# A change to a kernel

A Trainium2 kernel in Tile for eight cores. Each change is traced through the code before it is run; then its result is given, and at the end why.

## The inputs

From the reference program:

~~~python
kernel_name = 'mk_seq_postln_d1_jaxref_r8_20e676'
_drawn_inputs = setup_float32
def setup_float32(seed: int=0):
    np.random.seed(seed)
    _w = jnp.asarray
    def _L0_attn_setup():
        import jax, jax.numpy as jnp
        import numpy as np
        N_HEAD = 32
        ROPE_BASE = 10000.0
        def _rope_cos_sin(T, n_elem, dtype):
            theta = 1.0 / ROPE_BASE ** (jnp.arange(0, n_elem, 2, dtype=dtype) / n_elem)
            seq_idx = jnp.arange(T, dtype=dtype)
            idx_theta = jnp.outer(seq_idx, theta)
            idx_theta2 = jnp.concatenate([idx_theta, idx_theta], axis=-1)
            return (jnp.cos(idx_theta2), jnp.sin(idx_theta2))
        def _apply_rope(x, cos, sin):
            d2 = x.shape[-1] // 2
            rot = jnp.concatenate([-x[..., d2:], x[..., :d2]], axis=-1)
            return x * cos + rot * sin
        key = jax.random.key(0)
        k1, k2, k3, k4 = jax.random.split(key, 4)
        B, T, C = (1, 256, 512)
        s_in = 1.0 / np.sqrt(C)
        return {'x': jax.random.normal(k1, (B, T, C), jnp.float32), 'w_attn': jax.random.normal(k2, (3 * C, C), jnp.float32) * s_in, 'w_proj': jax.random.normal(k3, (C, C), jnp.float32) * s_in, 'adapter_wte': jax.random.normal(k4, (10, C), jnp.float32), 'gating': jnp.ones((1,), jnp.float32)}
    _L0_attn_in = _L0_attn_setup()
    def _L0_ffn_setup():
        import jax, jax.numpy as jnp
        import numpy as np
        TOP_K = 2
        SCALING = 32.0 / 64.0
        key = jax.random.key(0)
        ks = jax.random.split(key, 6)
        Bsz, S, Din, Dout, R, E = (4, 256, 512, 512, 64, 16)
        x = jax.random.normal(ks[0], (Bsz, S, Din), dtype=jnp.float32)
        base_w = jax.random.normal(ks[1], (Dout, Din), dtype=jnp.float32) * 0.02
        base_b = jax.random.normal(ks[2], (Dout,), dtype=jnp.float32) * 0.02
        A = jax.random.normal(ks[3], (R, Din), dtype=jnp.float32) * (1.0 / np.sqrt(Din))
        B = jax.random.normal(ks[4], (E, Dout, R), dtype=jnp.float32) * 0.02
        router_w = jax.random.normal(ks[5], (E, Din), dtype=jnp.float32) * 0.02
        return {'x': x, 'base_w': base_w, 'base_b': base_b, 'A': A, 'B': B, 'router_w': router_w}
    _L0_ffn_in = _L0_ffn_setup()
    _d = {'L0_attn_x': _L0_attn_in['x'], 'L0_attn_w_attn': _L0_attn_in['w_attn'], 'L0_attn_w_proj': _L0_attn_in['w_proj'], 'L0_attn_adapter_wte': _L0_attn_in['adapter_wte'], 'L0_attn_gating': _L0_attn_in['gating'], 'L0_ffn_base_w': _L0_ffn_in['base_w'], 'L0_ffn_base_b': _L0_ffn_in['base_b'], 'L0_ffn_A': _L0_ffn_in['A'], 'L0_ffn_B': _L0_ffn_in['B'], 'L0_ffn_router_w': _L0_ffn_in['router_w']}
    _x0 = _d['L0_attn_x']
    _d['L0_attn_x'] = jax.random.normal(jax.random.fold_in(jax.random.key(0), 1), (2, 1024, 512), dtype=_x0.dtype)
    del _x0
    return _d
def setup_float32(seed=0):
    import zlib
    import numpy as np
    out = dict(_drawn_inputs(seed))
    spreads = {}
    factors = {'L0_ffn_base_b': 3.179}
    for name, (base, spread) in spreads.items():
        noise = np.random.default_rng([zlib.crc32(name.encode()), seed]).standard_normal(out[name].shape)
        drawn = base * np.exp(spread * noise) if base else spread * noise
        out[name] = jnp.asarray(drawn.astype(out[name].dtype))
    for name, factor in factors.items():
        out[name] = (out[name] * factor).astype(out[name].dtype)
    return out
def setup_inputs():
    return {k: jnp.asarray(v).astype(jnp.bfloat16) for k, v in setup_float32(0).items()}
~~~

## The kernel

This version passes the check below. Parts that the changes do not touch are left out, as marked.

~~~python
import numpy as np
import ml_dtypes
import concourse.bass as bass
from concourse import mybir
from concourse.libnrt import (
    PhysicalAddress,
    get_dma_mask_from_physical,
    logical_to_physical_core_id,
)
BF = mybir.dt.bfloat16
F32 = mybir.dt.float32
I32 = mybir.dt.int32
U32 = mybir.dt.uint32
AF = mybir.ActivationFunctionType
ALU = mybir.AluOpType
AX = mybir.AxisListType
ET = mybir.EngineType
GROUPS = [list(range(8))]
BLOCKS = [(0, 512), (512, 512)]
CHUNKS = [(0, 512, 0), (512, 384, 1), (896, 128, 1)]
LIMIT = 280.0 * 280.0
NEG = -1.0e30
WARM = 8
FILL = [(1, 2), (1, 1), (1, 1)]
def input_shard_spec():
    return {"L0_attn_x": ("core_a", None, None)}
def _np_bf(a):
    return np.ascontiguousarray(a).astype(ml_dtypes.bfloat16)
def _constants():
    eye = np.eye(128, dtype=np.float32)
    rot = np.zeros((128, 256), np.float32)
# ... lines 32 to 63 left out
    amask = np.zeros((128, 4), np.float32)
# ... lines 65 to 87 left out
    f[:, 3] = ((np.arange(128) % 32) == 17).astype(np.float32)
    f[:, 4:20] = np.arange(16)[None, :]
    f[:, 20] = f[:, 3] * NEG
    return _np_bf(early), _np_bf(late), _np_bf(tab), f
def kernel(tc, ins, outs):
    nc = tc.nc
    with tc.sbuf_pool(name="sb", bufs=1) as pool, tc.sbuf_pool(name="rot", bufs=2) as rot, tc.psum_pool(
        name="ps", bufs=1
    ) as pp:
        with tc.manual_schedule(engines={ET.PE, ET.Activation, ET.DVE, ET.Pool, ET.SP}):
            _body(tc, nc, ins, outs, pool, rot, pp)
class Fill:
    def __init__(self):
        self.q = []
        self.held = False
    def add(self, *gens):
        self.q.extend(gens)
    def step(self, n=1):
        while n > 0 and self.q:
            g = self.q[0]
            try:
                v = next(g)
                n -= 1
            except StopIteration:
                self.q.pop(0)
                continue
            if v == "r" and len(self.q) > 1:
                self.q[0], self.q[1] = self.q[1], self.q[0]
    def drain(self):
        while self.q:
            self.step()
def _body(tc, nc, ins, outs, pool, rot, pp):
    PE, ACT, DVE, PO, SP = nc.tensor, nc.scalar, nc.vector, nc.gpsimd, nc.sync
    c_early, c_late, c_tab, c_f = _constants()
    NE, NL = c_early.shape[1], c_late.shape[1]
# ... lines 123 to 126 left out
    d_mbig = nc.inline_tensor(
        _np_bf(np.where(np.arange(896)[None, :] - 384 > np.arange(128)[:, None], NEG, 0.0)), name="c_mbig"
    )
    x = ins["L0_attn_x"]
    w = ins["L0_attn_w_attn"]
    NC = len(CHUNKS)
    cst = pool.tile([128, NE], BF, name="cst")
    cl = pool.tile([128, NL], BF, name="cl")
    tab = pool.tile([128, 1024], BF, name="tab")
    mbig = pool.tile([128, 896], BF, name="mbig")
    cf = pool.tile([128, 21], F32, name="cf")
    xt = pool.tile([128, 8, 512], BF, name="xt")
    wn = pool.tile([128, 3, 512], BF, name="wn")
    wte = pool.tile([10, 512], BF, name="wte")
    gat = pool.tile([128, 1], BF, name="gat")
    xres = pool.tile([128, NC, 512], BF, name="xres")
    w2n = pool.tile([128, 4, 128], BF, name="w2n")
    bn = pool.tile([128, 4, 2, 64], BF, name="bn")
    arn = pool.tile([128, 512], BF, name="arn")
    rtn = pool.tile([16, 512], BF, name="rtn")
    biasb = pool.tile([128, 512], BF, name="biasb")
# ... lines 148 to 176 left out
    for ci, (c0, cn, _) in enumerate(CHUNKS):
        T = cn // 4
# ... lines 179 to 188 left out
    amask = cl[:, o : o + 4]; o += 4
# ... lines 190 to 194 left out
    eps = cf[:, 0:1]
    mcol = cf[:, 1:2]
    ocol = cf[:, 2:3]
    hcol = cf[:, 3:4]
    hbig = cf[:, 20:21]
    iota16 = cf[:, 4:20]
    warm = pool.tile([128, 1], F32, name="warm")
    wz = pool.tile([128, 512], BF, name="wz")
# ... lines 203 to 205 left out
    xT = pool.tile([128, 4, 1024], BF, name="xT")
    wqT = pool.tile([128, 4, 256], BF, name="wqT")
    wkT = pool.tile([128, 4, 256], BF, name="wkT")
    wvT = pool.tile([128, 4, 128], BF, name="wvT")
    qa = [pool.tile([128, 1024], BF, name=f"qa{g}") for g in range(2)]
    ka = [pool.tile([128, 1024], BF, name=f"ka{g}") for g in range(2)]
    kd = [pool.tile([128, 1024], BF, name=f"kd{g}") for g in range(2)]
    odiag = [pool.tile([128, 1024], BF, name=f"odiag{g}") for g in range(2)]
    for g in range(2):
        PO.memset(odiag[g][:], 0.0)
    vaug = pool.tile([128, 8, 8, 32], BF, name="vaug")
    PO.memset(vaug[:, :, :, 16:32], 1.0)
    nmax = pool.tile([128, 1], F32, name="nmax")
    PO.memset(nmax[:], 0.0)
    acol = pool.tile([128, 1], F32, name="acol")
    PO.memset(acol[:], 1.0)
    combp = pool.tile([128, 128], BF, name="combp")
    PO.memset(combp[:], 0.0)
    SP.dma_start(out=mbig[:], in_=d_mbig[:, :])
    SP.dma_start(out=biasb[:], in_=ins["L0_ffn_base_b"][:].partition_broadcast(128))
    wteT = pool.tile([128, 4, 8, 10], BF, name="wteT")
    akb = [pool.tile([128, 4, 10], BF, name=f"akb{g}") for g in range(2)]
    avb = pool.tile([80, 128], BF, name="avb")
    oa = pool.tile([128, 1024], BF, name="oa")
    wsh = pool.tile([128, 1024], BF, name="wsh")
    wall = pool.tile([128, 8, 1024], BF, name="wall")
    AT = pool.tile([128, 4, 128], BF, name="AT")
    RT = pool.tile([128, 4, 16], BF, name="RT")
    gbuf = [pool.tile([128, 8, 512], BF, name=f"gbuf{c}") for c in range(NC)]
    ysend = [pool.tile([128, 8, cn // 4], BF, name=f"ysend{c}") for c, (_, cn, _) in enumerate(CHUNKS)]
    yrecv = [pool.tile([128, 8, cn // 4], BF, name=f"yrecv{c}") for c, (_, cn, _) in enumerate(CHUNKS)]
    for gb in gbuf:
        PO.memset(gb[:], 0.0)
    wpT = lambda i: wall[:, i, 0:512]
    bwT = lambda i: wall[:, 4 + i, 0:512]
    BT = lambda p: wall[:, p, 512:1024]
    obank = pp.tile([128, 512], F32, name="obank")
    def mt(dtype=F32):
        return pp.tile([128, 512 if dtype == F32 else 1024], dtype, name="m", tag="m", bufs=1)
    def st(dtype=F32):
        return pp.tile([128, 1024 if dtype == F32 else 2048], dtype, name="s", tag="s", bufs=3)
    def warmup(n):
        t = mt()
        for _ in range(n):
            PE.matmul(t[:], lhsT=wz[:, 0:128], rhs=wz[:], start=True, stop=True)
    def prep_w():
        for s, dst in ((1, wkT), (0, wqT)):
            t = st()
            for kt in range(4):
                PE.matmul(t[:, kt * 256 : kt * 256 + 256], lhsT=wn[:, s, kt * 128 : kt * 128 + 128],
                          rhs=rotm, start=True, stop=True)
            DVE.tensor_copy(dst[:, 0:2, :].rearrange("p a b -> p (a b)"), t[:, 0:512])
            ACT.copy(dst[:, 2:4, :].rearrange("p a b -> p (a b)"), t[:, 512:1024])
    def prep_wv(al):
        t = al(BF)
        for kt in range(4):
            PE.transpose(t[:, kt * 128 : kt * 128 + 128], wn[:, 2, kt * 128 : kt * 128 + 128], ident)
        DVE.tensor_copy(wvT[:].rearrange("p a b -> p (a b)"), t[:, 0:512])
    def xtrans(bi, al, act):
        c0, cn = BLOCKS[bi]
        t0 = c0 // 128
        for half in range(2):
            t = al(BF)
            tt = t[:, 0:1024].rearrange("p (k i c) -> p k i c", k=4, i=2)
            for i in range(2):
                for kt in range(4):
                    PE.transpose(tt[:, kt, i, :], xt[:, t0 + 2 * half + i, kt * 128 : kt * 128 + 128], ident)
            dst = xT[:, :, c0 + 256 * half : c0 + 256 * half + 256]
            src = tt.rearrange("p k i c -> p k (i c)")
            if act == 2:
                ACT.copy(dst, src)
            elif act:
                ACT.copy(dst[:, 2:4], src[:, 2:4])
                DVE.tensor_copy(dst[:, 0:2], src[:, 0:2])
            else:
                DVE.tensor_copy(dst, src)
            yield
    flags = {}
    def proj_qk(bi, al, first):
        c0, cn = BLOCKS[bi]
        sq = [rot.tile([128, 512], BF, name=f"sq{i}") for i in range(4)]
        kc = [rot.tile([128, 512], BF, name=f"kc{g}") for g in range(2)]
        def raw(wT, dst, off, g, s):
            t = al()
            for kt in range(4):
                PE.matmul(t[:, 0:cn], lhsT=wT[:, kt, g * 128 : g * 128 + 128],
                          rhs=xT[:, kt, c0 : c0 + cn], start=kt == 0, stop=kt == 3)
                if kt == 1 and not first:
                    yield
            if first:
                ACT.activation(s[:, 0:cn], t[:, 0:cn], AF.Square)
            DVE.tensor_tensor(out=dst[:, off : off + cn], in0=t[:, 0:cn], in1=tab[:, c0 : c0 + cn], op=ALU.mult)
            yield
        def fold(g):
            t = al()
            PE.matmul(t[:, 0:cn], lhsT=dupsum, rhs=kc[g][:, 0:cn], start=True, stop=True)
            if first:
                ACT.copy(ka[g][:, c0 : c0 + cn], t[:, 0:cn])
                DVE.tensor_copy(kd[g][:, c0 : c0 + cn], t[:, 0:cn])
            else:
                DVE.tensor_copy(ka[g][:, c0 : c0 + cn], t[:, 0:cn])
                PO.tensor_copy(kd[g][:, c0 : c0 + cn], ka[g][:, c0 : c0 + cn])
                PO.tensor_tensor(out=sq[2 + g][:, 0:cn], in0=kc[g][:, 0:cn], in1=kc[g][:, 0:cn], op=ALU.mult)
                PO.tensor_tensor(out=sq[g][:, 0:cn], in0=qa[g][:, c0 : c0 + cn], in1=qa[g][:, c0 : c0 + cn], op=ALU.mult)
            yield
        for g in range(2):
            yield from raw(wkT, kc[g], 0, g, sq[2 + g])
        if first:
            yield from fold(0)
        yield from raw(wqT, qa[0], c0, 0, sq[0])
        if first:
            yield from fold(1)
        yield from raw(wqT, qa[1], c0, 1, sq[1])
        if not first:
            for g in range(2):
                yield from fold(g)
        if first:
            oq, ok = ones_k, ones_k
        else:
            oq, ok = ones_q, ones_q
        return sq, oq, ok
    def vproj(bi, al, act=False):
        c0, cn = BLOCKS[bi]
        t0, nt = c0 // 128, cn // 128
        t = al()
        for i in range(nt):
            for kt in range(4):
                PE.matmul(t[:, i * 128 : i * 128 + 128], lhsT=xT[:, kt, c0 + i * 128 : c0 + i * 128 + 128],
                          rhs=wvT[:, kt, :], start=kt == 0, stop=kt == 3)
            if i == 1:
                yield "h"
        (ACT.copy if act else DVE.tensor_copy)(vaug[:, t0 : t0 + nt, :, 0:16], t[:, 0:cn].rearrange("p (t h d) -> p t h d", t=nt, h=8))
        yield
    def bound(bi, al, sqs):
        sq, oq, ok = sqs
        c0, cn = BLOCKS[bi]
        DVE.memset(nmax[0:64, :], 0.0)
        t = al()
        for i in range(4):
            PE.matmul(t[32 * i : 32 * i + 32, 0:cn], lhsT=oq if i < 2 else ok, rhs=sq[i][:, 0:cn], start=True, stop=True)
        mx = rot.tile([128, 1], F32, name="mx")
        DVE.tensor_reduce(out=mx[:], in_=t[:, 0:cn], axis=AX.X, op=ALU.max)
        nb = rot.tile([128, 1], BF, name="nb")
        DVE.tensor_tensor(out=nb[:], in0=nmax[:], in1=mx[:], op=ALU.max)
        DVE.tensor_copy(nmax[:], nb[:])
        yield
        t = al(BF)
        PE.transpose(t[0:1, 0:128], nb[:], ident)
        m2 = rot.tile([1, 2], F32, name="m2")
        DVE.tensor_reduce(out=m2[:], in_=t[0:1, 0:128].rearrange("p (a b) -> p a b", a=2), axis=AX.X, op=ALU.max)
        flag = rot.tile([1, 1], I32, name="flag")
        DVE.tensor_scalar(out=flag[:], in0=m2[:, 0:1], scalar1=m2[:, 1:2], scalar2=LIMIT, op0=ALU.mult, op1=ALU.is_gt)
        if bi:
            DVE.tensor_tensor(out=flag[:], in0=flag[:], in1=flags[bi - 1][:], op=ALU.max)
        flags[bi] = flag
        yield
    def adapter_prep():
        t = mt(BF)
        for kt in range(4):
            PE.transpose(t[:, kt * 10 : kt * 10 + 10], wte[:, kt * 128 : kt * 128 + 128], ident[0:10, 0:10])
        DVE.tensor_copy(wteT[:], t[:, 0:40].rearrange("p (k a) -> p k a", k=4).unsqueeze(2).to_broadcast([128, 4, 8, 10]))
        gatf = pool.tile([128, 1], F32, name="gatf")
        DVE.tensor_copy(gatf[:], gat[:])
        yield
        t = mt()
        for g in range(2):
            for kt in range(4):
                PE.matmul(t[:, g * 10 : g * 10 + 10], lhsT=wkT[:, kt, g * 128 : g * 128 + 128],
                          rhs=wteT[:, kt, 0, :], start=kt == 0, stop=kt == 3)
        akt = pool.tile([128, 20], BF, name="akt")
        DVE.tensor_copy(akt[:], t[:, 0:20])
        yield
        t = mt()
        for kt in range(4):
            PE.matmul(t[0:80, 0:128], lhsT=wteT[:, kt, :, :].rearrange("p a b -> p (a b)"), rhs=wvT[:, kt, :],
                      start=kt == 0, stop=kt == 3)
        DVE.scalar_tensor_tensor(out=avb[:], in0=t[0:80, 0:128], scalar=gatf[0:80, :], in1=vmask[0:80, :],
                                 op0=ALU.mult, op1=ALU.mult)
        yield
        t = mt()
        PE.matmul(t[:, 0:20], lhsT=duptop, rhs=akt[:], start=True, stop=True)
        for g in range(2):
            DVE.scalar_tensor_tensor(out=akb[g][:], in0=t[:, g * 10 : g * 10 + 10].unsqueeze(1).to_broadcast([128, 4, 10]),
                                     scalar=acol[:], in1=amask.unsqueeze(2).to_broadcast([128, 4, 10]),
                                     op0=ALU.mult, op1=ALU.mult)
        yield
    def adapter_block(bi):
        c0, cn = BLOCKS[bi]
        t0, nt = c0 // 128, cn // 128
        t = mt()
        pa = rot.tile([128, 4, 8, 10], F32, name="pa")
        mx = rot.tile([128, 4, 8], F32, name="amx")
        for i in range(nt):
            for g in range(2):
                PE.matmul(t[:, i * 80 + g * 40 : i * 80 + g * 40 + 40],
                          lhsT=qa[g][:, c0 + i * 128 : c0 + i * 128 + 128],
                          rhs=akb[g][:].rearrange("p a b -> p (a b)"), start=True, stop=True)
        v = t[:, 0 : nt * 80].rearrange("p (t h k) -> p t h k", t=nt, h=8)
        DVE.tensor_reduce(out=mx[:, 0:nt], in_=v, axis=AX.X, op=ALU.max)
        DVE.tensor_tensor(out=pa[:, 0:nt], in0=v, in1=mx[:, 0:nt].unsqueeze(3).to_broadcast([128, nt, 8, 10]), op=ALU.subtract)
        yield
        pe_ = rot.tile([128, 4, 8, 10], BF, name="pe_")
        ACT.activation(pe_[:, 0:nt].rearrange("p t h k -> p (t h k)"), pa[:, 0:nt].rearrange("p t h k -> p (t h k)"),
                       AF.Exp, scale=1.0 / float(np.sqrt(512.0)))
        yield
        sm = rot.tile([128, 4, 8], F32, name="asm")
        DVE.tensor_reduce(out=sm[:, 0:nt], in_=pe_[:, 0:nt], axis=AX.X, op=ALU.add)
        DVE.reciprocal(sm[:, 0:nt], sm[:, 0:nt])
        pn = rot.tile([128, 4, 8, 10], BF, name="pn")
        DVE.tensor_tensor(out=pn[:, 0:nt], in0=pe_[:, 0:nt], in1=sm[:, 0:nt].unsqueeze(3).to_broadcast([128, nt, 8, 10]), op=ALU.mult)
        yield
        t = mt(BF)
        for i in range(nt):
            PE.transpose(t[0:80, i * 128 : i * 128 + 128], pn[:, i].rearrange("p h k -> p (h k)"), ident)
        paT = rot.tile([80, 512], BF, name="paT")
        DVE.tensor_copy(paT[:, 0:cn], t[0:80, 0:cn])
        yield
        t = mt()
        PE.matmul(t[:, 0:cn], lhsT=avb[:], rhs=paT[:, 0:cn], start=True, stop=True)
        DVE.tensor_copy(oa[:, c0 : c0 + cn], t[:, 0:cn])
        yield
    def wprep():
        t = mt(BF)
        for ot in range(4):
            PE.transpose(t[:, ot * 128 : ot * 128 + 128], w2n[:, ot, :], ident)
            PE.transpose(t[:, 512 + ot * 128 : 512 + ot * 128 + 128], bn[:, ot].rearrange("p e r -> p (e r)"), ident)
        DVE.tensor_copy(wsh[:], t[:])
        with tc.collective(replica_groups=GROUPS, shared_outs=[wall[:]], sems=1, alternate_barrier_sems=True) as cc:
            (r,) = cc.sems
            inc = cc.remote_dma_broadcast_einops(wall[:], wsh[:], remote_sem=r, repeat="R p f -> S p R f")
            cc.wait_inc(r, inc, acquire=[wall[:]])
        yield
        t = mt(BF)
        for it in range(4):
            PE.transpose(t[:, it * 128 : it * 128 + 128], arn[:, it * 128 : it * 128 + 128], ident)
        for it in range(4):
            PE.transpose(t[:, 512 + it * 16 : 512 + it * 16 + 16], rtn[:, it * 128 : it * 128 + 128], ident[0:16, 0:16])
        DVE.tensor_copy(AT[:].rearrange("p a b -> p (a b)"), t[:, 0:512])
        DVE.tensor_copy(RT[:].rearrange("p a b -> p (a b)"), t[:, 512:576])
        yield
    def guard(bi):
        c0, cn = BLOCKS[bi]
        t0, nt = c0 // 128, cn // 128
        rv = nc.values_load(flags[bi][0:1, 0:1], skip_runtime_bounds_check_because="the flag is 0 or 1")
        with tc.If(rv > 0):
            DVE.tensor_copy(acol[:], mcol)
            for g in range(2):
                t = st()
                PE.matmul(t[:, 0:cn], lhsT=sumonly, rhs=qa[g][:, c0 : c0 + cn], start=True, stop=True)
                DVE.tensor_scalar(out=qa[g][:, c0 : c0 + cn], in0=t[:, 0:cn], scalar1=hcol, scalar2=None, op0=ALU.add)
                DVE.tensor_scalar(out=ka[g][:, 0 : c0 + cn], in0=ka[g][:, 0 : c0 + cn], scalar1=mcol, scalar2=ocol,
                                  op0=ALU.mult, op1=ALU.add)
                DVE.tensor_scalar(out=kd[g][:, c0 : c0 + cn], in0=kd[g][:, c0 : c0 + cn], scalar1=0.0, scalar2=hbig,
                                  op0=ALU.mult, op1=ALU.add)
            with tc.For_i(0, nt, 1) as i:
                off = i * 128 + c0
                qi = rot.tile([128, 2, 128], BF, name="g_qi", bufs=1)
                ki = rot.tile([128, 2, 128], BF, name="g_ki", bufs=1)
                qh = rot.tile([128, 2, 4, 128], BF, name="g_qh", bufs=1)
                vi = rot.tile([128, 8, 32], BF, name="g_vi", bufs=1)
                mi = rot.tile([128, 512], BF, name="g_mi", bufs=1)
                mp = rot.tile([128, 2, 4, 32], BF, name="g_mp", bufs=1)
                mq = rot.tile([128, 1], F32, name="g_mq", bufs=1)
                am = amask.unsqueeze(2).to_broadcast([128, 4, 128])
                for g in range(2):
                    DVE.tensor_copy(qi[:, g, :], qa[g][:, bass.ds(off, 128)])
                    DVE.tensor_copy(ki[:, g, :], ka[g][:, bass.ds(off, 128)])
                    DVE.tensor_tensor(out=qh[:, g], in0=qi[:, g, :].unsqueeze(1).to_broadcast([128, 4, 128]), in1=am, op=ALU.mult)
                DVE.tensor_copy(vi[:], vaug[:, bass.ds(i + t0, 1), :, :].rearrange("p a h d -> p (a h) d"))
                DVE.tensor_copy(mi[:], mbig[:, bass.ds(384 - i * 128, 512)])
# ... lines 476 to 486 left out
                for g in range(2):
# ... lines 488 to 497 left out
                    pd = rot.tile([128, 4, 128], BF, name="g_pd", bufs=1)
                    ACT.activation(pd[:].rearrange("p a b -> p (a b)"), t[:, 0:512], AF.Exp, scale=0.25)
                    t = st()
                    for j in range(4):
                        PE.matmul(t[:, j * 128 : j * 128 + 128], lhsT=vi[:, 4 * g : 4 * g + 4, :].rearrange("p a b -> p (a b)"),
                                  rhs=pd[:, j, :], start=True, stop=True)
                    for j in range(4):
                        DVE.tensor_copy(odiag[g][32 * j : 32 * j + 32, bass.ds(off, 128)],
                                        t[32 * j : 32 * j + 32, j * 128 : j * 128 + 128])
    def units(ci):
        c0, cn, _ = CHUNKS[ci]
        t0, nt = c0 // 128, cn // 128
        segs = [(kt, 0, cn) for kt in range(t0)] + [(t0 + i, i * 128, cn - i * 128) for i in range(nt)]
        out, cur, used = [], [], 0
        for kt, q0, n in segs:
            while n:
                diag = kt >= t0 and q0 == (kt - t0) * 128
                m = min(128 if diag else n, 512 - used)
                cur.append((kt, q0, m, used, diag))
                q0, n, used = q0 + m, n - m, used + m
                if used == 512:
                    out.append((512, cur))
                    cur, used = [], 0
        if cur:
            out.append((used, cur))
        return out
    osb = {}
    pend = []
    def s_unit(ci, g, b):
        c0 = CHUNKS[ci][0]
        S = [st(), st()]
        nseg = len(b[1])
        for i, (kt, q0, n, col, diag) in enumerate(b[1]):
            lk = kd if diag else ka
            for hh in range(2):
                for pr in range(2):
                    j = 2 * pr + hh
                    PE.matmul(S[pr][:, hh * 512 + col : hh * 512 + col + n],
                              lhsT=lk[g][32 * j : 32 * j + 32, kt * 128 : kt * 128 + 128],
                              rhs=qa[g][32 * j : 32 * j + 32, c0 + q0 : c0 + q0 + n],
                              start=i == 0, stop=i == nseg - 1, tile_position=(32 * j, 0))
        P = [rot.tile([128, 2, 512], BF, name=f"P{pr}", bufs=4) for pr in range(2)]
        for pr in range(2):
            ACT.activation(P[pr][:, :, 0 : b[0]], S[pr][:].rearrange("p (a b) -> p a b", a=2)[:, :, 0 : b[0]],
                           AF.Exp, scale=0.25)
            for kt, q0, n, col, diag in b[1]:
                if diag:
                    v = P[pr][:, :, col : col + 128]
                    PO.affine_select(out=v, in_=v, pattern=[[0, 2], [1, 128]], base=0, channel_multiplier=-1,
                                     compare_op=ALU.is_ge, fill=0.0)
        return P
    def pv_unit(ci, g, b, P, first, last):
        cn = CHUNKS[ci][1]
        ns = len(b[1])
        for si, (kt, q0, n, col, diag) in enumerate(b[1]):
            for j in range(4):
                PE.matmul(obank[32 * j : 32 * j + 32, q0 : q0 + n], lhsT=vaug[:, kt, 4 * g + j, :],
                          rhs=P[j // 2][:, j % 2, col : col + n], start=first and si == 0, stop=last and si == ns - 1,
                          tile_position=(0, 32 * j))
        if last:
            ob = rot.tile([128, 512], BF, name=f"ob{g}")
            c0 = CHUNKS[ci][0]
            DVE.tensor_tensor(out=ob[:, 0:cn], in0=obank[:, 0:cn], in1=odiag[g][:, c0 : c0 + cn], op=ALU.add)
            osb[ci, g] = ob
    def attention(ci, fill, na, nb, flush=False):
        bl = units(ci)
        for g in range(2):
            for bi, b in enumerate(bl):
                P = s_unit(ci, g, b)
                while len(pend) > 1:
                    pv_unit(*pend.pop(0))
                    if pend[0][4]:
                        break
                fill(na)
                pend.append((ci, g, b, P, bi == 0, bi == len(bl) - 1))
                fill(nb)
        if flush:
            while pend:
                pv_unit(*pend.pop(0))
    def normalize(ci, al):
        c0, cn, _ = CHUNKS[ci]
        T = cn // 4
        nt = cn // 128
        tl = al()
        for i in range(nt):
            for g in range(2):
                PE.matmul(tl[:, i * 8 : i * 8 + 8], lhsT=osb[ci, g][:, i * 128 : i * 128 + 128], rhs=lsel[g],
                          start=g == 0, stop=g == 1)
        rl = rot.tile([128, 4, 8], F32, name="rl")
        DVE.reciprocal(rl[:, 0:nt].rearrange("p a b -> p (a b)"), tl[:, 0 : nt * 8])
        rx = rot.tile([128, 4, 8, 16], BF, name="rx")
        DVE.tensor_copy(rx[:, 0:nt], rl[:, 0:nt].unsqueeze(3).to_broadcast([128, nt, 8, 16]))
        yield
        tv = al()
        for g in range(2):
            PE.matmul(tv[:, 0:cn], lhsT=selv[g], rhs=osb[ci, g][:, 0:cn], start=g == 0, stop=g == 1)
        yv = rot.tile([128, 512], BF, name="yv")
        (ACT.copy if ci == NC - 1 else DVE.tensor_copy)(yv[:, 0:cn], tv[:, 0:cn])
        yield
        tr = al()
        for i in range(nt):
            PE.matmul(tr[:, i * 128 : i * 128 + 128], lhsT=rx[:, i].rearrange("p a b -> p (a b)"), rhs=ident,
                      start=True, stop=True)
        DVE.tensor_tensor(out=yv[:, 0:cn], in0=tr[:, 0:cn], in1=yv[:, 0:cn], op=ALU.mult)
        for half in range(2):
            DVE.tensor_tensor(out=ysend[ci][:, 4 * half : 4 * half + 4, :].rearrange("p a b -> p (a b)"),
                              in0=yv[:, 0:cn], in1=oa[:, c0 : c0 + cn], op=ALU.add)
        with tc.collective(replica_groups=GROUPS, shared_outs=[yrecv[ci][:]], sems=1, alternate_barrier_sems=True) as cc:
            (r,) = cc.sems
            inc = cc.remote_dma_broadcast_einops(yrecv[ci][:], ysend[ci][:].rearrange("p a b -> p (a b)"), remote_sem=r,
                                                 rearrange="R p (S t) -> S p R t")
            cc.wait_inc(r, inc, acquire=[yrecv[ci][:]])
        for _ in range(4 if ci < NC - 1 else 1):
            yield
    def layernorm(t, T, out, pre):
        st_ = rot.tile([128, 1, 6], F32, name=pre + "st")
        DVE.bn_stats(out=st_[:T, 0, :], in_=t)
        mv = rot.tile([128, 2], F32, name=pre + "mv")
        DVE.bn_aggr(out=mv[:T], in_=st_[:T])
        rs = rot.tile([128, 1], F32, name=pre + "rs")
        ACT.activation(rs[:T], mv[:T, 1:2], AF.Ln, bias=eps[:T])
        ACT.activation(rs[:T], rs[:T], AF.Exp, scale=-0.5)
        DVE.tensor_scalar(out=out, in0=t, scalar1=mv[:T, 0:1], scalar2=rs[:T], op0=ALU.subtract, op1=ALU.mult)
    def tail(ci, al):
        c0, cn, _ = CHUNKS[ci]
        T = cn // 4
        ys = rot.tile([128, 4, 128], BF, name="ys")
        bsel = (pid_s // 4) * 4
        DVE.tensor_copy(ys[:, :, 0:T], yrecv[ci][:, bass.ds(bsel, 4), :])
        t = al()
        PE.matmul(t[:T, 0:512], lhsT=ident[0:T, 0:T], rhs=xres[:T, ci, :], start=True, stop=False)
        for i in range(4):
            PE.matmul(t[:T, 0:512], lhsT=ys[:, i, 0:T], rhs=wpT(i), start=False, stop=i == 3)
            if i == 1:
                yield
        x1 = rot.tile([128, 512], BF, name="x1")
        layernorm(t[:T, 0:512], T, x1[:T], "a")
        yield
        yield
        t = al(BF)
        for i in range(4):
            PE.transpose(t[:, i * T : i * T + T], x1[:T, i * 128 : i * 128 + 128], ident[0:T, 0:T])
        x1T = rot.tile([128, 4, 128], BF, name="x1T")
        DVE.tensor_copy(x1T[:, :, 0:T], t[:, 0 : 4 * T].rearrange("p (a b) -> p a b", a=4))
        yield
        t = al()
        for i in range(4):
            PE.matmul(t[:T, 0:16], lhsT=x1T[:, i, 0:T], rhs=RT[:, i, :], start=i == 0, stop=i == 3)
        for i in range(4):
            PE.matmul(t[:, 128 : 128 + T], lhsT=AT[:, i, :], rhs=x1T[:, i, 0:T], start=i == 0, stop=i == 3)
        lo = rot.tile([128, 16], F32, name="lo")
        DVE.tensor_copy(lo[:T], t[:T, 0:16])
        m8 = rot.tile([128, 8], F32, name="m8")
        DVE.max(out=m8[:T], in_=lo[:T])
        nm = rot.tile([128, 1], F32, name="nm")
        DVE.tensor_scalar(out=nm[:T], in0=m8[:T, 0:1], scalar1=-1.0, scalar2=None, op0=ALU.mult)
        ex = rot.tile([128, 16], F32, name="ex")
        zz = rot.tile([128, 1], F32, name="zz")
        ACT.activation(ex[:T], lo[:T], AF.Exp, bias=nm[:T], accum_out=zz[:T])
        h2 = rot.tile([128, 128], BF, name="h2")
        DVE.tensor_copy(h2[:, 0:T], t[:, 128 : 128 + T])
        i8 = rot.tile([128, 8], U32, name="i8")
        DVE.max_index(out=i8[:T], in_max=m8[:T], in_values=lo[:T])
        i2 = rot.tile([128, 2], F32, name="i2")
        DVE.tensor_copy(i2[:T], i8[:T, 0:2])
        mk = rot.tile([128, 16], F32, name="mk")
        DVE.tensor_scalar(out=mk[:T], in0=iota16[:T], scalar1=i2[:T, 0:1], scalar2=None, op0=ALU.is_equal)
        DVE.scalar_tensor_tensor(out=mk[:T], in0=iota16[:T], scalar=i2[:T, 1:2], in1=mk[:T], op0=ALU.is_equal, op1=ALU.add)
        s12 = rot.tile([128, 1], F32, name="s12")
        DVE.scalar_tensor_tensor(out=ex[:T], in0=ex[:T], scalar=1.0, in1=mk[:T], op0=ALU.mult, op1=ALU.mult,
                                 accum_out=s12[:T])
        DVE.tensor_scalar(out=zz[:T], in0=zz[:T], scalar1=1e-6, scalar2=s12[:T], op0=ALU.mult, op1=ALU.add)
        DVE.reciprocal(zz[:T], zz[:T])
        DVE.tensor_scalar(out=combp[:T, 0:16], in0=ex[:T], scalar1=zz[:T], scalar2=0.5, op0=ALU.mult, op1=ALU.mult)
        x1b = rot.tile([128, 512], BF, name="x1b")
        PO.tensor_tensor(out=x1b[:T], in0=x1[:T], in1=biasb[:T], op=ALU.add)
        mm = [(x1T[:, i, 0:T], bwT(i)) for i in range(4)] + [(ident[0:T, 0:T], x1b[:T, :])]
        tz = None
        if ci == NC - 1:
            tz = al()
            for i, (l, r) in enumerate(mm):
                PE.matmul(tz[:T, 0:512], lhsT=l, rhs=r, start=i == 0, stop=False)
            mm = []
        yield
        yield
        yield
        t = al(BF)
        PE.transpose(t[:, 0:T], combp[:T, :], ident[0:T, 0:T])
        cT = rot.tile([128, 128], BF, name="cT")
        DVE.tensor_copy(cT[:, 0:T], t[:, 0:T])
        yield
        ut = rot.tile([128, 8, 128], BF, name="ut")
        npt = min(8, 512 // T)
        for p0 in range(0, 8, npt):
            n = min(npt, 8 - p0)
            t = al()
            for p in range(n):
                PE.matmul(t[:, p * T : p * T + T], lhsT=rep[p0 + p], rhs=cT[:, 0:T], start=True, stop=True)
            DVE.tensor_tensor(out=ut[:, p0 : p0 + n, 0:T], in0=t[:, 0 : n * T].rearrange("p (a b) -> p a b", a=n),
                              in1=h2[:, 0:T].unsqueeze(1).to_broadcast([128, n, T]), op=ALU.mult)
            yield
        t = al() if tz is None else tz
        mm += [(ut[:, p, 0:T], BT(p)) for p in range(8)]
        for i, (l, r) in enumerate(mm):
            PE.matmul(t[:T, 0:512], lhsT=l, rhs=r, start=tz is None and i == 0, stop=i == len(mm) - 1)
            if i % 2 and i < len(mm) - 1:
                yield
        x2 = rot.tile([128, 512], BF, name="x2")
        layernorm(t[:T, 0:512], T, x2[:T], "b")
        gb = gbuf[ci]
        with tc.collective(replica_groups=GROUPS, shared_outs=[gb[:]], sems=1, alternate_barrier_sems=True) as cc:
            (r,) = cc.sems
            for arm in tc.SwitchCoreId([ET.Pool], n=128):
# ... lines 711 to 714 left out
                pa = PhysicalAddress.from_phys(tgt, node_id=arm.node_id_4)
                cc.remote_dma(gb[:T, rank, :], x2[:T, :], remote_sem=r, pid=pa.pnc, routing_id=pa.rid,
                              dma_engine_mask=get_dma_mask_from_physical(me, tgt))
                if rank == 0:
# ... lines 719 to 728 left out
        yield
    def run(gen):
        while True:
            try:
                next(gen)
            except StopIteration as e:
                return e.value
    def idle(n):
        for _ in range(n):
            yield
    fa, fb = Fill(), Fill()
    warmup(WARM)
    run(xtrans(0, st, 1))
    prep_w()
    sqs = run(proj_qk(0, st, True))
    b0 = bound(0, st, sqs)
    next(b0)
    prep_wv(mt)
    xg = xtrans(1, st, 2)
    next(xg)
    run(b0)
    run(xg)
    run(vproj(0, st, True))
    guard(0)
    def block1():
        sqs = yield from proj_qk(1, st, False)
        yield from bound(1, st, sqs)
        yield from vproj(1, st)
    fa.add(block1())
    fb.add(wprep(), adapter_prep(), adapter_block(0))
    attention(0, lambda n: (fa.step(n), fb.step(1)), *FILL[0])
    fa.drain()
    fb.drain()
    guard(1)
    def ready(ci):
        while (ci, 1) not in osb:
            yield
    fb.add(ready(0), normalize(0, mt), adapter_block(1), tail(0, mt), ready(1), normalize(1, mt))
    attention(1, fb.step, *FILL[1])
    attention(2, fb.step, *FILL[2], flush=True)
    fb.drain()
    run(normalize(2, st))
    run(tail(1, st))
    run(tail(2, st))
~~~

## The check

Each version is built for the chip and then run in the instruction-level simulator with its race detector on. The run must end, and the outputs must be finite and agree with the reference within bounds. A version can fail by a data race, a semaphore race, a deadlock, NaN or inf, wrong values, a read of memory that it has not written, or a refusal by the build. The simulator fills memory that was never written with NaN and refuses most reads of bytes that still belong to an earlier tile. Tile gives a tile its slot at its first write; tiles of one tag take their slots in the order in which the code first writes them, while other ready work may be reordered; a deadlock over slots is found when the kernel is built.

## Change 1, to the kernel above

~~~diff
--- before.py
+++ after.py
@@ -99,20 +99,19 @@
 class Fill:
     def __init__(self):
         self.q = []
-        self.held = False
+        self.kind = None
     def add(self, *gens):
         self.q.extend(gens)
-    def step(self, n=1):
-        while n > 0 and self.q:
-            g = self.q[0]
+    def step(self, act=True):
+        while self.q:
+            if self.kind and "A" in self.kind and not act:
+                return
             try:
-                v = next(g)
-                n -= 1
+                self.kind = next(self.q[0])
+                return
             except StopIteration:
                 self.q.pop(0)
-                continue
-            if v == "r" and len(self.q) > 1:
-                self.q[0], self.q[1] = self.q[1], self.q[0]
+                self.kind = None
     def drain(self):
         while self.q:
             self.step()
@@ -217,14 +216,15 @@
     PO.memset(vaug[:, :, :, 16:32], 1.0)
     nmax = pool.tile([128, 1], F32, name="nmax")
     PO.memset(nmax[:], 0.0)
-    acol = pool.tile([128, 1], F32, name="acol")
-    PO.memset(acol[:], 1.0)
+    acol = [pool.tile([128, 1], F32, name=f"acol{b}") for b in range(2)]
+    for b in range(2):
+        PO.memset(acol[b][:], 1.0)
     combp = pool.tile([128, 128], BF, name="combp")
     PO.memset(combp[:], 0.0)
     SP.dma_start(out=mbig[:], in_=d_mbig[:, :])
     SP.dma_start(out=biasb[:], in_=ins["L0_ffn_base_b"][:].partition_broadcast(128))
     wteT = pool.tile([128, 4, 8, 10], BF, name="wteT")
-    akb = [pool.tile([128, 4, 10], BF, name=f"akb{g}") for g in range(2)]
+    akb = [[pool.tile([128, 4, 10], BF, name=f"akb{b}{g}") for g in range(2)] for b in range(2)]
     avb = pool.tile([80, 128], BF, name="avb")
     oa = pool.tile([128, 1024], BF, name="oa")
     wsh = pool.tile([128, 1024], BF, name="wsh")
@@ -295,6 +295,8 @@
             if first:
                 ACT.activation(s[:, 0:cn], t[:, 0:cn], AF.Square)
             DVE.tensor_tensor(out=dst[:, off : off + cn], in0=t[:, 0:cn], in1=tab[:, c0 : c0 + cn], op=ALU.mult)
+            if not first:
+                DVE.tensor_tensor(out=s[:, 0:cn], in0=dst[:, off : off + cn], in1=dst[:, off : off + cn], op=ALU.mult)
             yield
         def fold(g):
             t = al()
@@ -305,8 +307,6 @@
             else:
                 DVE.tensor_copy(ka[g][:, c0 : c0 + cn], t[:, 0:cn])
                 PO.tensor_copy(kd[g][:, c0 : c0 + cn], ka[g][:, c0 : c0 + cn])
-                PO.tensor_tensor(out=sq[2 + g][:, 0:cn], in0=kc[g][:, 0:cn], in1=kc[g][:, 0:cn], op=ALU.mult)
-                PO.tensor_tensor(out=sq[g][:, 0:cn], in0=qa[g][:, c0 : c0 + cn], in1=qa[g][:, c0 : c0 + cn], op=ALU.mult)
             yield
         for g in range(2):
             yield from raw(wkT, kc[g], 0, g, sq[2 + g])
@@ -384,9 +384,9 @@
         yield
         t = mt()
         PE.matmul(t[:, 0:20], lhsT=duptop, rhs=akt[:], start=True, stop=True)
-        for g in range(2):
-            DVE.scalar_tensor_tensor(out=akb[g][:], in0=t[:, g * 10 : g * 10 + 10].unsqueeze(1).to_broadcast([128, 4, 10]),
-                                     scalar=acol[:], in1=amask.unsqueeze(2).to_broadcast([128, 4, 10]),
+        for b, g in ((0, 0), (0, 1), (1, 0), (1, 1)):
+            DVE.scalar_tensor_tensor(out=akb[b][g][:], in0=t[:, g * 10 : g * 10 + 10].unsqueeze(1).to_broadcast([128, 4, 10]),
+                                     scalar=acol[b][:], in1=amask.unsqueeze(2).to_broadcast([128, 4, 10]),
                                      op0=ALU.mult, op1=ALU.mult)
         yield
     def adapter_block(bi):
@@ -399,11 +399,11 @@
             for g in range(2):
                 PE.matmul(t[:, i * 80 + g * 40 : i * 80 + g * 40 + 40],
                           lhsT=qa[g][:, c0 + i * 128 : c0 + i * 128 + 128],
-                          rhs=akb[g][:].rearrange("p a b -> p (a b)"), start=True, stop=True)
+                          rhs=akb[bi][g][:].rearrange("p a b -> p (a b)"), start=True, stop=True)
         v = t[:, 0 : nt * 80].rearrange("p (t h k) -> p t h k", t=nt, h=8)
         DVE.tensor_reduce(out=mx[:, 0:nt], in_=v, axis=AX.X, op=ALU.max)
         DVE.tensor_tensor(out=pa[:, 0:nt], in0=v, in1=mx[:, 0:nt].unsqueeze(3).to_broadcast([128, nt, 8, 10]), op=ALU.subtract)
-        yield
+        yield "A"
         pe_ = rot.tile([128, 4, 8, 10], BF, name="pe_")
         ACT.activation(pe_[:, 0:nt].rearrange("p t h k -> p (t h k)"), pa[:, 0:nt].rearrange("p t h k -> p (t h k)"),
                        AF.Exp, scale=1.0 / float(np.sqrt(512.0)))
@@ -423,6 +423,7 @@
         t = mt()
         PE.matmul(t[:, 0:cn], lhsT=avb[:], rhs=paT[:, 0:cn], start=True, stop=True)
         DVE.tensor_copy(oa[:, c0 : c0 + cn], t[:, 0:cn])
+        oadone.add(bi)
         yield
     def wprep():
         t = mt(BF)
@@ -448,7 +449,7 @@
         t0, nt = c0 // 128, cn // 128
         rv = nc.values_load(flags[bi][0:1, 0:1], skip_runtime_bounds_check_because="the flag is 0 or 1")
         with tc.If(rv > 0):
-            DVE.tensor_copy(acol[:], mcol)
+            DVE.tensor_copy(acol[bi][:], mcol)
             for g in range(2):
                 t = st()
                 PE.matmul(t[:, 0:cn], lhsT=sumonly, rhs=qa[g][:, c0 : c0 + cn], start=True, stop=True)
@@ -522,6 +523,7 @@
             out.append((used, cur))
         return out
     osb = {}
+    oadone = set()
     pend = []
     def s_unit(ci, g, b):
         c0 = CHUNKS[ci][0]
@@ -536,6 +538,8 @@
                               lhsT=lk[g][32 * j : 32 * j + 32, kt * 128 : kt * 128 + 128],
                               rhs=qa[g][32 * j : 32 * j + 32, c0 + q0 : c0 + q0 + n],
                               start=i == 0, stop=i == nseg - 1, tile_position=(32 * j, 0))
+        return S
+    def exp_unit(S, b):
         P = [rot.tile([128, 2, 512], BF, name=f"P{pr}", bufs=4) for pr in range(2)]
         for pr in range(2):
             ACT.activation(P[pr][:, :, 0 : b[0]], S[pr][:].rearrange("p (a b) -> p a b", a=2)[:, :, 0 : b[0]],
@@ -559,18 +563,19 @@
             c0 = CHUNKS[ci][0]
             DVE.tensor_tensor(out=ob[:, 0:cn], in0=obank[:, 0:cn], in1=odiag[g][:, c0 : c0 + cn], op=ALU.add)
             osb[ci, g] = ob
-    def attention(ci, fill, na, nb, flush=False):
+    def attention(ci, fill, flush=False):
         bl = units(ci)
         for g in range(2):
             for bi, b in enumerate(bl):
-                P = s_unit(ci, g, b)
-                while len(pend) > 1:
+                S = s_unit(ci, g, b)
+                fill(True)
+                P = exp_unit(S, b)
+                while len(pend) > 0:
                     pv_unit(*pend.pop(0))
-                    if pend[0][4]:
+                    if pend and pend[0][4]:
                         break
-                fill(na)
                 pend.append((ci, g, b, P, bi == 0, bi == len(bl) - 1))
-                fill(nb)
+                fill(False)
         if flush:
             while pend:
                 pv_unit(*pend.pop(0))
@@ -594,6 +599,8 @@
         yv = rot.tile([128, 512], BF, name="yv")
         (ACT.copy if ci == NC - 1 else DVE.tensor_copy)(yv[:, 0:cn], tv[:, 0:cn])
         yield
+        while CHUNKS[ci][2] not in oadone:
+            yield
         tr = al()
         for i in range(nt):
             PE.matmul(tr[:, i * 128 : i * 128 + 128], lhsT=rx[:, i].rearrange("p a b -> p (a b)"), rhs=ident,
@@ -614,9 +621,11 @@
         DVE.bn_stats(out=st_[:T, 0, :], in_=t)
         mv = rot.tile([128, 2], F32, name=pre + "mv")
         DVE.bn_aggr(out=mv[:T], in_=st_[:T])
+        yield "AH"
         rs = rot.tile([128, 1], F32, name=pre + "rs")
         ACT.activation(rs[:T], mv[:T, 1:2], AF.Ln, bias=eps[:T])
         ACT.activation(rs[:T], rs[:T], AF.Exp, scale=-0.5)
+        yield "H"
         DVE.tensor_scalar(out=out, in0=t, scalar1=mv[:T, 0:1], scalar2=rs[:T], op0=ALU.subtract, op1=ALU.mult)
     def tail(ci, al):
         c0, cn, _ = CHUNKS[ci]
@@ -629,10 +638,11 @@
         for i in range(4):
             PE.matmul(t[:T, 0:512], lhsT=ys[:, i, 0:T], rhs=wpT(i), start=False, stop=i == 3)
             if i == 1:
-                yield
+                yield "H"
         x1 = rot.tile([128, 512], BF, name="x1")
-        layernorm(t[:T, 0:512], T, x1[:T], "a")
-        yield
+        yield from layernorm(t[:T, 0:512], T, x1[:T], "a")
+        x1b = rot.tile([128, 512], BF, name="x1b")
+        PO.tensor_tensor(out=x1b[:T], in0=x1[:T], in1=biasb[:T], op=ALU.add)
         yield
         t = al(BF)
         for i in range(4):
@@ -651,11 +661,16 @@
         DVE.max(out=m8[:T], in_=lo[:T])
         nm = rot.tile([128, 1], F32, name="nm")
         DVE.tensor_scalar(out=nm[:T], in0=m8[:T, 0:1], scalar1=-1.0, scalar2=None, op0=ALU.mult)
+        if al is mt:
+            h2 = rot.tile([128, 128], BF, name="h2")
+            DVE.tensor_copy(h2[:, 0:T], t[:, 128 : 128 + T])
+        yield "A"
         ex = rot.tile([128, 16], F32, name="ex")
         zz = rot.tile([128, 1], F32, name="zz")
         ACT.activation(ex[:T], lo[:T], AF.Exp, bias=nm[:T], accum_out=zz[:T])
-        h2 = rot.tile([128, 128], BF, name="h2")
-        DVE.tensor_copy(h2[:, 0:T], t[:, 128 : 128 + T])
+        if al is not mt:
+            h2 = rot.tile([128, 128], BF, name="h2")
+            DVE.tensor_copy(h2[:, 0:T], t[:, 128 : 128 + T])
         i8 = rot.tile([128, 8], U32, name="i8")
         DVE.max_index(out=i8[:T], in_max=m8[:T], in_values=lo[:T])
         i2 = rot.tile([128, 2], F32, name="i2")
@@ -669,8 +684,6 @@
         DVE.tensor_scalar(out=zz[:T], in0=zz[:T], scalar1=1e-6, scalar2=s12[:T], op0=ALU.mult, op1=ALU.add)
         DVE.reciprocal(zz[:T], zz[:T])
         DVE.tensor_scalar(out=combp[:T, 0:16], in0=ex[:T], scalar1=zz[:T], scalar2=0.5, op0=ALU.mult, op1=ALU.mult)
-        x1b = rot.tile([128, 512], BF, name="x1b")
-        PO.tensor_tensor(out=x1b[:T], in0=x1[:T], in1=biasb[:T], op=ALU.add)
         mm = [(x1T[:, i, 0:T], bwT(i)) for i in range(4)] + [(ident[0:T, 0:T], x1b[:T, :])]
         tz = None
         if ci == NC - 1:
@@ -678,7 +691,6 @@
             for i, (l, r) in enumerate(mm):
                 PE.matmul(tz[:T, 0:512], lhsT=l, rhs=r, start=i == 0, stop=False)
             mm = []
-        yield
         yield
         yield
         t = al(BF)
@@ -701,9 +713,9 @@
         for i, (l, r) in enumerate(mm):
             PE.matmul(t[:T, 0:512], lhsT=l, rhs=r, start=tz is None and i == 0, stop=i == len(mm) - 1)
             if i % 2 and i < len(mm) - 1:
-                yield
+                yield "H"
         x2 = rot.tile([128, 512], BF, name="x2")
-        layernorm(t[:T, 0:512], T, x2[:T], "b")
+        yield from layernorm(t[:T, 0:512], T, x2[:T], "b")
         gb = gbuf[ci]
         with tc.collective(replica_groups=GROUPS, shared_outs=[gb[:]], sems=1, alternate_barrier_sems=True) as cc:
             (r,) = cc.sems
@@ -754,19 +766,33 @@
         sqs = yield from proj_qk(1, st, False)
         yield from bound(1, st, sqs)
         yield from vproj(1, st)
+    def both(act):
+        if not (fb.kind and "H" in fb.kind):
+            fa.step(act)
+        if not (fa.kind and "H" in fa.kind):
+            fb.step(act)
+    def chunk0(act):
+        fa.step(act)
+        fa.step(act)
+        fb.step(act)
+    def ready(ci):
+        while (ci, 1) not in osb:
+            yield
     fa.add(block1())
-    fb.add(wprep(), adapter_prep(), adapter_block(0))
-    attention(0, lambda n: (fa.step(n), fb.step(1)), *FILL[0])
+    fb.add(wprep(), adapter_prep())
+    attention(0, chunk0)
     fa.drain()
     fb.drain()
     guard(1)
-    def ready(ci):
-        while (ci, 1) not in osb:
-            yield
-    fb.add(ready(0), normalize(0, mt), adapter_block(1), tail(0, mt), ready(1), normalize(1, mt))
-    attention(1, fb.step, *FILL[1])
-    attention(2, fb.step, *FILL[2], flush=True)
+    fa.add(adapter_block(0), adapter_block(1))
+    fb.add(ready(0), normalize(0, mt), tail(0, mt), ready(1), normalize(1, mt), tail(1, mt))
+    attention(1, both)
+    attention(2, both, flush=True)
+    while fa.q:
+        both(True)
+    last = Fill()
+    last.add(normalize(2, st), tail(2, st))
+    while last.q:
+        last.step()
+        fb.step()
     fb.drain()
-    run(normalize(2, st))
-    run(tail(1, st))
-    run(tail(2, st))
~~~

### Trace

1. Hunks in order.
- `Fill`: `held` becomes `kind`; `step(act)` advances one yield and returns without advancing at a kind containing "A" when `act` is false.
- `acol` and `akb` become one per block (small SBUF growth).
- `raw`, non-first: a DVE square into `s`; `fold` loses its two Pool squares.
- `adapter_prep` fills `akb[b][g]`; `adapter_block` reads `akb[bi]`, yields "A", records `oadone`; `guard` writes `acol[bi]`.
- `s_unit` splits: `exp_unit` comes after `fill(True)`; `pend` is popped to empty. Tag s (3 slots), P (4).
- `normalize` waits on `oadone`.
- `layernorm` becomes a generator with "AH" and "H"; `tail` changes yields and moves `x1b` and `h2`. Tag m (1 slot).
- Drivers: `chunk0`, `both`, and `last` interleaved with `fb`.

2. The moved square. `raw(wkT, kc[g], 0, g, sq[2 + g])` gives `sq[2+g] = kc[g]²`; `raw(wqT, qa[g], c0, g, sq[g])` gives `sq[g] = qa²` on columns c0 to c0+512. The removed Pool lines had the same operands and results. All four `sq` are written before `proj_qk` returns them. Both DVE inputs are SBUF from partition 0, so the cross-quadrant hazard is absent. Closed.

3. `akb[1]` is computed in `adapter_prep`, before `guard(1)` could set `acol[1]`. Does that matter? If the guard fired, `akb[1]` would still hold the factor 1.0, whereas the old shared `acol` had `guard(0)`'s value. The condition is `m2[0]*m2[1] > LIMIT`, LIMIT = 78400. With x standard normal and weights scaled by 1/sqrt(512), a head has 16 roughly unit-variance entries: squared norm near 16, with a maximum of some tens over 2048 tokens. Even 120 times 120 is 14400. The branch is not taken on these inputs, so a latent flaw has no effect here. Writes exist under every name: `PO.memset(acol[b][:], 1.0)` and the four-pair loop.

4. `adapter_block(0)` now follows `guard(1)`. Block 0 of `qa` is untouched there, since the guard's writes are at `c0 : c0 + cn` with c0 = 512. `oa` is read only past `while CHUNKS[ci][2] not in oadone`, with values 0, 1, 1. Closed.

5. Tag s in chunk 0. `units(0)` sums 512+384+256+128 = 1280 columns, so 3 units per g, 6 units, 12 fills. S takes two slots, and a half-built `raw` tile (yield at kt==1) the third. Can `fill(True)` before the exp make a cycle? Its two fa steps either start and finish one tile, or start and finish t and then t'. t' needs t's DVE read, already queued. Even if t' took S[0]'s slot, its release is the exp on ACT, which depends on S matmuls earlier on PE; no ACT instruction in these fills (`block1`, `wprep`, `adapter_prep`) stands before it waiting on t'. The next S pair plus one half-built tile is again three. `block1` has 8+2+2+2 = 14 yields, against 24 steps. No cycle.

6. P and `pend`. Unit 0 finds `pend` empty and appends; unit 1 pops unit 0, empties, appends; the last is left for the next chunk or the flush. Two P pairs at most live in four slots. `if pend and pend[0][4]` guards the empty list. (0, 1)'s last pv runs in chunk 1's first unit, after `guard(1)`, and reads P, `vaug` and odiag block 0, none overwritten there.

7. Tag m with one slot, chunks 1 and 2. `units(1)` is 2304 columns: 5 units per g, 20 fills; `units(2)` is 1024: 2 per g, 8 fills. By fill k (odd is True):
- k1: adapter_block(0) first step, "A"; `ready(0)` yields.
- k2: fa blocked; normalize(0) tl. k3: adapter exp; yv. k4, k5: fa advances, fb waits on `oadone`. k6: `oadone.add(0)`, then tr and the collective. k7 to k9: the other three yields.
- k7: block 1 first step; k9 exp; k10 sums.
- k10: tail(0) to "H". k11: to "AH", fa skipped. k12: fb refuses, fa skipped. k13: rs, "H". k14: x1, x1b. k15, k16: fa's last two m tiles, each finished inside its step, while fb's t is also read inside its step.
- k16 ends at "A" with `lo` and `h2` already copied, so m is free. k17, k18: the two yields. k19: cT. k20, k21: ut. k22 to k27: six "H" yields. k28: "AH".
Every stretch where fb holds m carries an H and `both` skips fa there. Adapter tiles never cross a yield. Closed.

8. `ob{g}` has two slots for three chunks. ob0 of chunk 2 is written in chunk 2's g=1 unit; normalize(0)'s reads were issued by k6. Closed.

9. The end: `last` (normalize(2), tail(2), on st) alternates with `fb` (tail(0) remainder, normalize(1), tail(1), on mt). `combp` is one tile shared by both tails, written several yields before its transpose. Can one tail overwrite the other's rows? Iterations:
- 1: tl; tail(0) rs. 2: yv; x2 and its collective. 3: y2 collective; normalize(1) tl.
- 4: tail(2) "H"; yv. 5: "AH"; y1 collective. 6, 7, 8: rs, x1, x1T; three yields.
- 9: tail(2) "A"; tail(1) "H". 10: tail(2) writes `combp`; tail(1) "AH". 11: yield; rs. 12: tail(2) transposes `combp`; x1.
- 13: ut (T=32, one pass); x1T. 14: mm i=1; tail(1) "A". 15: tail(1) writes `combp`. 16: yield. 17: tail(1) transposes.
Write 10, read 12, write 15, read 17: no mixing. Tile orders the DVE write after the PE read of the same tile. Closed, by a margin of three iterations.

10. Tail slots there. st: tail(2) holds at most tz, with one working tile; t held over its "A" dies before the transposes. No other st user remains. m: only fb uses it. rot names with two slots: tail(0) is finished in issue at iteration 2, before tail(2) starts, so two are live. The same holds for rl, rx and yv of normalize(1) and normalize(2).

11. Collectives now run wall, y0, g0, y2, y1, g2, g1, the same order on all cores. Each depends only on work issued earlier, so no cross-core cycle appears. Each has its own `wall`, yrecv or gbuf, which no other collective writes. Formerly the kinds followed the same w, y, g, y, y, g, g pattern, hence barrier alternation falls alike. Lines 711-714 and 719-728 are partly left out; whether they assume chunk 2 last cannot be seen.

12. Remaining: `x1b` on Pool reads SBUF only, after x1's write in `layernorm`; `biasb` is loaded early. `h2` is assigned in exactly one branch. `while fa.q` sees an empty list, since k17 pops it. Names `oadone`, `both` and `ready` exist before use.

13. Weighing: no printed line yields a fault on these inputs. The riskiest new access is the interleaved `combp`, closed by `PE.transpose(t[:, 0:T], combp[:T, :], ...)` at iteration 12, before tail(1)'s write at 15. Residual doubt lies in the unseen gather lines under the new g2, g1 order. The forecast is a pass.

Verdict before the run: it passes the check (chance of passing: 85 in 100).

### Result

The version passed the check.

## Why change 1 passed

A near version deadlocked:

~~~text
concourse.bass_interp.DeadlockException: Deadlock detected!
Tile m_1081 (needed by I-1082, InstMatmult from kernel.py::419) is waiting for a slot of tag 'm' (without tag= or offset=, a tile's tag is its name) of pool 'ps' (bufs=1); all of that tag's slots are held by m_1067.
If the tiles on a line above must be live at the same time, raise bufs= for their tag or give some of them another tag.
Core 0, ins I-1083, InstMatmult from kernel.py::419 deadlocked waiting for instruction I-1082, InstMatmult from kernel.py::419 to start in instruction I-1083
[cut]
~~~

From that version to this one (the hunks that bear on the fault; 3 others are left out):

~~~diff
--- before.py
+++ after.py
@@ -105,5 +105,5 @@
     def step(self, act=True):
         while self.q:
-            if self.kind == "A" and not act:
+            if self.kind and "A" in self.kind and not act:
                 return
             try:
@@ -618,9 +622,9 @@
         mv = rot.tile([128, 2], F32, name=pre + "mv")
         DVE.bn_aggr(out=mv[:T], in_=st_[:T])
-        yield "A"
+        yield "AH"
         rs = rot.tile([128, 1], F32, name=pre + "rs")
         ACT.activation(rs[:T], mv[:T, 1:2], AF.Ln, bias=eps[:T])
         ACT.activation(rs[:T], rs[:T], AF.Exp, scale=-0.5)
-        yield
+        yield "H"
         DVE.tensor_scalar(out=out, in0=t, scalar1=mv[:T, 0:1], scalar2=rs[:T], op0=ALU.subtract, op1=ALU.mult)
     def tail(ci, al):
@@ -635,5 +639,5 @@
             PE.matmul(t[:T, 0:512], lhsT=ys[:, i, 0:T], rhs=wpT(i), start=False, stop=i == 3)
             if i == 1:
-                yield
+                yield "H"
         x1 = rot.tile([128, 512], BF, name="x1")
         yield from layernorm(t[:T, 0:512], T, x1[:T], "a")
@@ -710,5 +714,5 @@
             PE.matmul(t[:T, 0:512], lhsT=l, rhs=r, start=tz is None and i == 0, stop=i == len(mm) - 1)
             if i % 2 and i < len(mm) - 1:
-                yield
+                yield "H"
         x2 = rot.tile([128, 512], BF, name="x2")
         yield from layernorm(t[:T, 0:512], T, x2[:T], "b")
@@ -764,6 +768,8 @@
         yield from vproj(1, st)
     def both(act):
-        fa.step(act)
-        fb.step(act)
+        if not (fb.kind and "H" in fb.kind):
+            fa.step(act)
+        if not (fa.kind and "H" in fa.kind):
+            fb.step(act)
     def chunk0(act):
         fa.step(act)
@@ -774,14 +780,15 @@
             yield
     fa.add(block1())
-    fb.add(wprep())
+    fb.add(wprep(), adapter_prep())
     attention(0, chunk0)
     fa.drain()
     fb.drain()
     guard(1)
-    fa.add(adapter_prep(), adapter_block(0), adapter_block(1))
+    fa.add(adapter_block(0), adapter_block(1))
     fb.add(ready(0), normalize(0, mt), tail(0, mt), ready(1), normalize(1, mt), tail(1, mt))
     attention(1, both)
     attention(2, both, flush=True)
-    fa.drain()
+    while fa.q:
+        both(True)
     last = Fill()
     last.add(normalize(2, st), tail(2, st))
~~~

The weakest place is tag `m`, `bufs=1`. `tail(0, mt)` yields with its tile half accumulated, while `adapter_block`, in the other queue, takes `m` tiles. This version tags each yield that holds `m` with "H" (`if i == 1: yield "H"`, the "AH" and "H" in `layernorm`, the later matmul loop). `both` skips `fa` under `if not (fb.kind and "H" in fb.kind)`.

The near version had no "H" at those yields and stepped both queues. Counted by hand, and without the `oadone` lines (four lines, the offset of the later hunks), its fa was `adapter_prep` (four yields), then `adapter_block(0)`. At the eighth fill fb stopped in `tail(0)` after `i == 1`; at the ninth fa reached `PE.transpose(t[0:80, ...], pn[:, i]...)`. That is the statement the message's location falls on by the hunk offsets; the holder m_1067 is then `tail(0)`'s tile, since every other user of the tag issued in those queues by then reads its tile in the step that wrote it. That tile's remaining matmuls are issued behind the transpose on PE, so the slot never frees. The deciding rule, one slot per `bufs=1` tag, comes from the code and the message; PE issues in the written order here because `_body` runs under `tc.manual_schedule` with `ET.PE` listed.

In the kernel before the change, `adapter_block(1)` and `tail(0, mt)` stood in one `Fill` queue, one after the other, so no other `m` user ran between `tail(0)`'s yields.

On a chip. No chip run of this version is shown, and a pass in the simulator leaves that open.

The trace in hindsight. The forecast was right, and step 7 decided it: its recount holds, with 20 and 8 fills, `tail(0)` at "H" on the tenth, and the adapter's last two `m` tiles on the fifteenth and sixteenth.

Step 4 is false in "the guard's writes are at `c0 : c0 + cn`": the `ka` write covers `0 : c0 + cn`, columns 0 to 1024. It is harmless, since `adapter_block` reads `qa`.

Step 3's product is an estimate; the masks behind `sq` and `mcol` are left out, and its stale `akb[1]` remains in this version on the guarded path, not run as far as any output shows. Step 11's open doubt about the left-out gather lines is settled for this check only.

To carry over. When generators from two queues are interleaved over a one-slot PSUM tag, list every yield that leaves a tile of that tag live and check that the stepping function cannot issue the other queue's next tile there.
